# A change to a kernel

A Trainium2 kernel in raw Bass. Each change is traced through the code before it is run; then its result is given, and at the end why.

## The inputs

The reference program's inputs, by name, type and shape:

~~~text
x: float32 [16, 56, 128]
ctx_1024: float32 [16, 1500, 128]
L0_attn_Wqk_t: float32 [128, 128]
L0_attn_Wv_t: float32 [128, 128]
L0_attn_Wo_t: float32 [128, 128]
L0_attn_tau_t: float32 [16, 1, 1]
L0_attn_Wqk_c: float32 [128, 128]
L0_attn_Wv_c: float32 [128, 128]
L0_attn_Wo_c: float32 [128, 128]
L0_attn_tau_c: float32 [8, 1, 1]
L0_attn_ln1_w: float32 [128]
L0_attn_ln1_b: float32 [128]
L0_attn_ln2_w: float32 [128]
L0_attn_ln2_b: float32 [128]
L0_attn_gamma1: float32 [128]
L0_attn_gamma2: float32 [128]
L0_xattn_wq: float32 [128, 128]
L0_xattn_bq: float32 [128]
L0_xattn_wk: float32 [128, 128]
L0_xattn_bk: float32 [128]
L0_xattn_wv: float32 [128, 128]
L0_xattn_bv: float32 [128]
L0_xattn_wo: float32 [128, 128]
L0_xattn_bo: float32 [128]
L0_ffn_gate_w: float32 [8, 128]
L0_ffn_wg: float32 [8, 512, 128]
L0_ffn_wu: float32 [8, 512, 128]
L0_ffn_wd: float32 [8, 128, 512]
~~~

## The kernel

This version passes the check below. Parts that the changes do not touch are left out, as marked.

~~~python
from contextlib import ExitStack
import numpy as np
import concourse.bass as bass
from concourse import mybir
F32 = mybir.dt.float32
F32R = mybir.dt.float32r
ALU = mybir.AluOpType
ACT = mybir.ActivationFunctionType
AX = mybir.AxisListType
B, N, D, S = 16, 56, 128, 1500
H, DH = 16, 8
CH, CD = 8, 16
E, I = 8, 512
EPS = 1e-5
PAIRS = B // 2
PITCH = 64
HQ = H * N
HALF = HQ // 2
# ... lines 19 to 22 left out
IT = I // 128
GH = 4
GROUPS = H // GH
SHIFT_ROW = 3 * GH * DH
BLOCK = 32
BLOCKS = D // BLOCK
# ... lines 29 to 32 left out
class Steps:
    def __init__(self, engine, sem):
        self.engine, self.sem, self.n = engine, sem, 0
    def mark(self, instruction):
        instruction.then_inc(self.sem, 1)
        self.n += 1
# ... lines 39 to 41 left out
        self.engine = engine
        return self
def shape_constants():
    row = np.arange(128)
    ident = np.eye(128)
    head = (row[:, None] // DH == np.arange(H)[None, :]) * 1.0
    den = (row[:, None] == 32 * (row[None, :] // 32) + 16) * 1.0
# ... lines 49 to 55 stand in the diff
    for name, a in parts.items():
        at[name] = (n, a.shape[1])
        lots.append(a.astype(np.float32))
        n += a.shape[1]
    return np.concatenate(lots, axis=1), at
def build(nc, x_in, ctx_in, mats_in, rows_in, cols_in, gate_in, consts_in, const_at, wgu_in, wd_in, out):
    ctx = ExitStack()
    with ctx:
        def sb(name, shape, dt=F32):
            return ctx.enter_context(nc.sbuf_tensor(name, shape, dt))
        def sem(name):
            return ctx.enter_context(nc.semaphore(name))
        PS = ctx.enter_context(nc.psum_tensor("PS", [128, 8, 512], F32))
        X = sb("X", [128, PAIRS, D])
        mats = sb("mats", [128, len(MATS), D])
        rows = sb("rows", [128, len(ROWS), D])
# ... lines 72 to 74 left out
        MAT = {n: mats[:, k, :] for k, n in enumerate(MATS)}
        ROW = {n: rows[:, k, :] for k, n in enumerate(ROWS)}
        COL = {n: cols[:, k:k + 1] for k, n in enumerate(COLS)}
        C = {n: consts[:, a:a + w] for n, (a, w) in const_at.items()}
# ... lines 79 to 195 left out
        def read_values(dve, b, j, c, bank=MISC):
# ... lines 197 to 199 left out
            nc.vector.tensor_tensor(
# ... lines 201 to 203 left out
                .broadcast_to([KR, 4, H // 2, 2 * DH]), ALU.add).then_inc(v_ready, 1)
# ... lines 205 to 209 left out
        with s1:
# ... lines 211 to 283 left out
            with nc.Block() as block:
                @block.sync
                def _(sp):
                    sp.dma_start(X[:, :, :], x_in).then_inc(x_loaded, 16)
                    sp.dma_start(consts[:, :], consts_in).then_inc(consts_loaded, 16)
                    sp.dma_start(cols[:, :], cols_in).then_inc(consts_loaded, 16)
                    sp.dma_start(rows[:, :, :], rows_in).then_inc(consts_loaded, 16)
                    sp.dma_start(mats[:, :, :], mats_in).then_inc(weights_loaded, 16)
                    sp.dma_start(gate[:, :], gate_in).then_inc(weights_loaded, 16)
# ... lines 293 to 295 left out
                def _(pool):
# ... lines 297 to 332 left out
                    nc.gpsimd.memset(gram_left[PITCH // 2:PITCH, :, :], 0.0).then_inc(left_filled, 1)
# ... lines 334 to 338 left out
                def _(act):
# ... lines 340 to 346 left out
                    for c in range(2):
                        act.wait_ge(qk_projected, c + 1)
                        nc.scalar.copy(qkT[:, c * 512:(c + 1) * 512], PS[:, 6 + c, :]).then_inc(qk_read, 1)
# ... lines 350 to 402 left out
                    for c in range(2):
                        act.wait_ge(vc_projected, c + 1)
                        nc.scalar.copy(qkT[:, c * 512:(c + 1) * 512], PS[:, 6 + c, :]).then_inc(vc_ready, 1)
                    for c in range(2):
                        act.wait_ge(gram_shift, c + 1)
                        part = attn[:, 8 * c:8 * c + 8, :]
                        nc.scalar.activation(part, part, ACT.Exp, scale=-1.0).then_inc(gram_exp, 1)
# ... lines 410 to 415 left out
                def _(dve):
# ... lines 417 to 431 left out
                    def scale_tokens(c):
                        part = slice(c * 512, (c + 1) * 512)
# ... lines 434 to 458 left out
                    def normalise(p, j):
                        dve.wait_ge(exp_ready, p + 1)
                        tile = by_head(probs[:, p % PROBS, :])
                        nc.vector.tensor_reduce(out=row_sum[:, j, :], in_=tile, axis=AX.X, op=ALU.add).then_inc(sum_done, 1)
# ... lines 463 to 506 left out
                    for c in range(2):
                        part, least = attn[:, 8 * c:8 * c + 8, :], gmin[:, 8 * c:8 * c + 8]
# ... lines 509 to 517 left out
                    for c in range(2):
                        part, total = attn[:, 8 * c:8 * c + 8, :], gsum[:, 8 * c:8 * c + 8]
# ... lines 520 to 537 left out
                def _(pe):
# ... lines 539 to 542 left out
                                last = nc.tensor.transpose(PS[:, c, 128 * p:128 * p + 128], Y[:, 4 * c + p, :], C["ident"])
# ... lines 544 to 644 left out
                    for b in range(B):
# ... lines 646 to 651 left out
                        for q in range(BLOCKS):
                            own = slice(BLOCK * q, BLOCK * q + BLOCK)
# ... lines 654 to 661 left out
                    for c in range(2):
                        pe.wait_ge(gram_ready, c + 1)
                        for g in range(8 * c, 8 * c + 8):
                            for q in range(BLOCKS):
                                own = slice(BLOCK * q, BLOCK * q + BLOCK)
# ... lines 667 to 694 left out
        with s2, s3:
# ... lines 696 to 715 left out
            def bank_turns():
                bank_of, uses = {}, 0
                for t in range(KT):
                    first, second, third = max_chunks(t)
# ... lines 720 to 735 left out
            q_all = sb2("q_all", [128, B * PITCH])
            Y2 = q_all[:, :].rearrange("p (a d) -> p a d", a=PAIRS)
            q_hi = sb2("q_hi", [128, B * PITCH], F32R)
# ... lines 739 to 748 left out
            UNITS, LAG, RING3 = 2 * IT, 3, 4
            PT, HP = 2 * N, PAIRS // 2
            BN = B * N
            s2.close()
            def sb3(name, shape, dt=F32):
                return s3.enter_context(nc.sbuf_tensor(name, shape, dt))
            logit = sb3("logit", [PT, PAIRS, E])
            weight = sb3("weight", [PT, PAIRS, E])
# ... lines 757 to 766 stand in the diff
            d_hi = sb3("d_hi", [128, 2, IT, D], F32R)
            d_lo = sb3("d_lo", [128, 2, IT, D], F32R)
            next_hi = sb3("next_hi", [128, 2, HALF], F32R)
# ... lines 770 to 776 stand in the diff
            w_hi = [[k_hi[:, j, I * side:I * side + I] for side in range(2)] for j in range(2)]
            w_lo = [[k_lo[:, j, I * side:I * side + I] for side in range(2)] for j in range(2)]
            xw = [k_full[:, HALF * c:HALF * c + HALF] for c in range(2)]
            xw_hi = [[k_hi[:, c, 2 * I:2 * I + HALF] for c in range(2)], [next_hi[:, c, :] for c in range(2)]]
            xw_lo = [[k_lo[:, c, 2 * I:2 * I + HALF] for c in range(2)], [next_lo[:, c, :] for c in range(2)]]
# ... lines 782 to 796 left out
            weights_turned = sem("weights_turned")
            rows_copied = sem("rows_copied")
# ... lines 799 to 803 left out
            gate_done = sem("gate_done")
            gated_ready = sem("gated_ready")
            up_done = sem("up_done")
            hidden_ready = sem("hidden_ready")
            hidden_rounded = sem("hidden_rounded")
# ... lines 809 to 814 stand in the diff
            stored = sem("stored")
            NORM_GROUPS = [(0, range(0, HP)), (1, range(HP, PAIRS - 1)), (1, range(PAIRS - 1, PAIRS))]
            FREE = [index for index in TURNING_BANKS if index != BANK_OF["out", 0]]
            NORM_BANKS = [FREE[0], FREE[1], FREE[1]]
            ROUTE_BANKS, ROWS_BANKS, SPREAD_BANKS = [FREE[0], FREE[1]], [FREE[1], FREE[1]], [FREE[0], FREE[1]]
# ... lines 820 to 822 left out
            def gate_turn(e, k):
                if isinstance(e, int) and e < 2:
                    return IT * (2 * (k // IT) + e) + k % IT
                return UNITS * e + k
            def use_bank(j, use):
                return PS[:, 2 + (len(UP_USES) * j + UP_USES.index(use)) % 4, 0:HALF]
            def spread_bank(e, j, c):
                if isinstance(e, int) and e == 0:
                    return PS[:, SPREAD_BANKS[c], 0:HALF]
                return use_bank(1 - j, ("spread", c))
            def use_released(e, use):
                kind, n = use
                return (hidden_split, UNITS * e + n + 1) if kind == "up" else (xw_ready, 2 * (e + 1) + n + 1)
# ... lines 836 to 877 left out
            with nc.Block() as block:
                @block.sync
                def _(sp):
                    def load_stack(b, j):
                        if isinstance(b, int) and b < 2:
                            sp.wait_ge(k_lo_ready, KC * (b + 1))
                        else:
                            sp.wait_ge(s_done, KT * (b - 1))
                        for q, part in enumerate((k_hi, k_lo, k_hi)):
                            for g in range(GROUPS):
                                sp.dma_start(k_stack[32 * q:32 * q + 32, j, g, :].bitcast(F32),
                                             part[32 * g:32 * g + 32, j, :].bitcast(F32)).then_inc(stack_loaded[j], 16)
# ... lines 890 to 895 left out
                    def load_shift(b, j, a):
                        sp.wait_ge(rows_ready, 2 * b + a + 1)
# ... lines 898 to 901 left out
                    sp.wait_ge(q_first, 1)
                    load_copies(slice(0, 2), first_copies_loaded)
                    sp.wait_ge(ones_ready, 1)
                    sp.dma_start(k_stack[SHIFT_ROW:SHIFT_ROW + 1, :, :, :].rearrange("p j g k -> p (j g) k").bitcast(F32),
                                 ones_row.unsqueeze(1).broadcast_to([1, 2 * GROUPS, S])).then_inc(ones_loaded, 16)
                    for a in range(2):
                        load_shift(0, 0, a)
                    sp.wait_ge(v_projected, KC)
                    load_ctx(sp, 2, 0)
                    sp.wait_ge(q_rest, 1)
                    load_copies(slice(2, B), copies_loaded)
                    def period(b, j, u):
# ... lines 914 to 916 left out
                        if exists(b + 3, B):
                            sp.wait_ge(v_projected, KC * (b + 2))
                            load_ctx(sp, b + 3, 1 - j)
                        if exists(b + 1, B):
                            load_shift(b + 1, 1 - j, 1)
                        if isinstance(b, int) and b == B - 3:
                            for e in range(2):
                                load_gate_up(sp, e, e)
                                load_down(sp, e, e)
                    pipelined(sp, period, B)
                    def load_expert(e, j, u):
                        if exists(e + 2, E):
                            sp.wait_ge(down_split, e + 1)
                            load_gate_up(sp, e + 2, j)
                            load_down(sp, e + 2, j)
                    load_expert(0, 0, 0)
                    other_experts(sp, load_expert)
                    for c in range(2):
                        sp.wait_ge(summed, c + 1)
                        sp.dma_start(out[:, HP * c:HP * c + HP, :], X[:, HP * c:HP * c + HP, :]).then_inc(stored, 16)
                    sp.wait_ge(stored, 32)
                @block.gpsimd
                def _(pool):
                    layernorm_power(pool, 3, slice(0, 1))
                    pool.wait_ge(rstd_ready, 4)
                    nc.gpsimd.memset(ones_row, 1.0).then_inc(ones_ready, 1)
                    pool.wait_ge(ones_ready, 1)
                    layernorm_power(pool, 4, slice(1, PAIRS))
# ... lines 945 to 950 left out
                    def blocks(b, j):
                        q = q_hi[:, :].bitcast(F32).rearrange("p (b n) -> p b n", n=PITCH)[:, bass.ds(b, 1), 0:N]
                        nc.gpsimd.tensor_tensor(q_block_hi[:, j, :].rearrange("p (h n) -> p h n", h=H),
                                                q.broadcast_to([128, H, N]),
                                                C["head"].unsqueeze(2).broadcast_to([128, H, N]), ALU.mult
                                                ).then_inc(q_blocks, 1)
                    def stack_queries(b, j):
                        lay = [SHIFT_ROW, GROUPS, GH, N]
                        own = C["quarter"][0:SHIFT_ROW, :].unsqueeze(1).unsqueeze(3).broadcast_to(lay)
                        nc.gpsimd.tensor_tensor(
                            q_stack[0:SHIFT_ROW, j, :].rearrange("p (g h n) -> p g h n", g=GROUPS, h=GH),
                            q_copies[:, :, bass.ds(b, 1), :].bitcast(F32).broadcast_to(lay), own, ALU.mult
# ... lines 963 to 967 left out
                    rest = slice(2 * PITCH, B * PITCH)
                    nc.gpsimd.tensor_tensor(q_all[:, rest], q_all[:, rest], q_hi[:, rest].bitcast(F32), ALU.subtract
# ... lines 970 to 972 left out
                    nc.gpsimd.tensor_tensor(X[:, :, :], X[:, :, :], ROW["bo"].unsqueeze(1).broadcast_to([128, PAIRS, D]),
                                            ALU.add).then_inc(o_scaled, 1)
# ... lines 975 to 986 left out
                    def split_gate_up(e, j, side, rounded, split):
                        pool.wait_ge(rounded, e + 1)
                        nc.gpsimd.tensor_tensor(w_lo[j][side], w_gate_up[:, j, I * side:I * side + I],
                                                w_hi[j][side].bitcast(F32), ALU.subtract).then_inc(split, 1)
                    def split_down(e, j):
                        pool.wait_ge(down_rounded, e + 1)
                        nc.gpsimd.tensor_tensor(d_lo[:, j, :, :], w_down[:, j, :, :],
                                                d_hi[:, j, :, :].bitcast(F32), ALU.subtract).then_inc(down_split, 1)
                    def split_weighted(e, j, c):
                        pool.wait_ge(xw_rounded, 2 * e + c + 1)
                        nc.gpsimd.tensor_tensor(xw_lo[j][c], xw[c], xw_hi[j][c].bitcast(F32), ALU.subtract
# ... lines 998 to 1003 stand in the diff
                    split_down(0, 0)
                    layernorm_power(pool, 6, slice(PAIRS - 1, PAIRS))
                    split_weighted(0, 0, 1)
                    pool.wait_ge(y3_turned, 3)
                    nc.gpsimd.memset(outT[:, :, N:PITCH], 0.0).then_inc(out_cleared, 1)
# ... lines 1009 to 1020 left out
                def _(act):
                    def copy_y2(c, dst, src):
                        act.wait_ge(y2_turned, c + 1)
                        nc.scalar.copy(dst, src).then_inc(y2_copied, 1)
                    read_keys(act, 1, 1, 0, 0, FIRST_KEY_BANKS[0])
                    copy_y2(0, T[:, 0:2 * PITCH], PS[:, 1, 0:2 * PITCH])
# ... lines 1027 to 1029 left out
                    for p in range(1, PAIRS):
                        last = nc.scalar.activation(Y2[:, p, :], X[:, p, :], ACT.Identity, bias=mean_shift[:, p:p + 1],
# ... lines 1032 to 1036 left out
                    for c, part in enumerate(REST):
# ... lines 1038 to 1041 left out
                        nc.scalar.copy(q_hi[:, part], q_all[:, part]).then_inc(q_rounded, 1)
# ... lines 1043 to 1048 left out
                    def exps(b, t):
# ... lines 1050 to 1052 left out
                        nc.scalar.activation(P[:, t % RING, :].rearrange("p (a n) -> p a n", a=2),
                                             PS[0:KR, 2 * (t % 2):2 * (t % 2) + 2, 0:HALF], ACT.Exp).then_inc(p_ready, 1)
                    def copy_sums(b):
                        act.wait_ge(pv_done, KT * (b + 1))
                        act.wait_ge(o_scaled, b + 1)
                        nc.scalar.copy(heads_sum[:, :], OSUM).then_inc(o_copied, 1)
                    for a in range(2):
                        negate_rows(0, 0, 0, a)
                    def round_gate_up(e, j, u, side, rounded):
                        act.wait_ge(gate_up_loaded[j], 16 * (u + 1))
                        nc.scalar.copy(w_hi[j][side], w_gate_up[:, j, I * side:I * side + I]).then_inc(rounded, 1)
                    def exp_weights(c):
                        act.wait_ge(route_shifted, c + 1)
                        own = weight[:, HP * c:HP * c + HP, :]
                        nc.scalar.activation(own, own, ACT.Exp).then_inc(route_exp, 1)
# ... lines 1068 to 1086 left out
                    def round_down(e, j, u):
                        act.wait_ge(down_loaded[j], 16 * (u + 1))
                        nc.scalar.copy(d_hi[:, j, :, :], w_down[:, j, :, :]).then_inc(down_rounded, 1)
                    def round_weighted(e, j, c):
                        act.wait_ge(xw_ready, 2 * e + c + 1)
                        nc.scalar.copy(xw_hi[j][c], xw[c]).then_inc(xw_rounded, 1)
                    def silu(e, j, k):
                        act.wait_ge(gate_done, gate_turn(e, k) + 1)
                        nc.scalar.activation(gated[:, j, k, :], PS[:, k % 2, 0:HALF], ACT.Silu).then_inc(gated_ready, 1)
                    def round_hidden(e, j, k):
                        act.wait_ge(hidden_ready, UNITS * e + k + 1)
                        if later(e, 1) or k >= RING3:
                            act.wait_ge(down_done, UNITS * e + k - RING3 + 1)
                        nc.scalar.copy(hid_hi[:, k % RING3, :], use_bank(j, ("up", k))).then_inc(hidden_rounded, 1)
                    round_weighted(0, 0, 0)
                    copy_sums(B - 1)
                    silu(0, 0, 0)
                    round_down(0, 0, 0)
                    for k in range(1, IT):
                        silu(0, 0, k)
                    silu(1, 1, 0)
                    round_hidden(0, 0, 0)
                    silu(1, 1, 1)
                    silu(1, 1, 2)
# ... lines 1111 to 1126 stand in the diff
                    round_down(1, 1, 0)
                    round_hidden(0, 0, 5)
                    round_gate_up(2, 0, 1, 0, gate_rounded)
# ... lines 1130 to 1139 stand in the diff
                                    round_gate_up(e + 1, 1 - j, u if j == 0 else u + 1, 1, up_rounded)
                                if k == 3:
                                    round_weighted(e + 1, 1 - j, 0)
                                if k == 4:
                                    act.wait_ge(down_done, UNITS * e)
                                    round_down(e + 1, 1 - j, u if j == 0 else u + 1)
                                if k == 7:
                                    round_weighted(e + 1, 1 - j, 1)
# ... lines 1148 to 1158 stand in the diff
                    step.mark(take_stats(X, range(1)))
                    step.wait()
                    join_stats(range(1))
                    take_stats(X, range(1, 4))
                    dve.wait_ge(rstd_ready, 4)
                    nc.vector.tensor_scalar(Y2[:, 0, :], X[:, 0, :], moments[:, 0, 0:1], rstd[:, 0:1], ALU.subtract, ALU.mult
                                            ).then_inc(y2_ready, 1)
                    step.mark(take_stats(X, range(4, PAIRS)))
                    step.wait()
                    join_stats(range(1, PAIRS))
                    first = slice(0, 2 * PITCH)
                    dve.wait_ge(q_projected, 1)
                    step.mark(nc.vector.tensor_scalar(q_all[:, first], PS[:, 0, first], COL["bq"], DH ** -0.5,
                                                      ALU.add, ALU.mult))
                    step.wait()
                    step.mark(nc.vector.tensor_copy(q_hi[:, first], q_all[:, first]))
                    step.wait()
                    for a in range(2):
                        heads = slice(H // 2 * a, H // 2 * a + H // 2)
                        lay = [128, H // 2, N]
                        nc.vector.tensor_tensor(q_block_hi[:, 0, HALF * a:HALF * a + HALF].rearrange("p (h n) -> p h n", n=N),
                                                q_hi[:, 0:N].bitcast(F32).unsqueeze(1).broadcast_to(lay),
                                                C["head"][:, heads].unsqueeze(2).broadcast_to(lay), ALU.mult
                                                ).then_inc(first_blocks, 1)
                    nc.vector.tensor_tensor(q_all[:, first], q_all[:, first], q_hi[:, first].bitcast(F32), ALU.subtract
                                            ).then_inc(q_first, 1)
                    def take_max(b, j, n):
                        dve.wait_ge(max_scored, QT7 * KC * b + n + 1)
                        nc.vector.tensor_reduce(out=chunk_max[:, n // KC, n % KC:n % KC + 1],
                                                in_=PS[:, max_bank(b, n), 0:KW], axis=AX.X, op=ALU.max
                                                ).then_inc(max_taken, 1)
                    def join_max(b, a):
# ... lines 1191 to 1194 left out
                        nc.vector.tensor_reduce(out=max_turn[:, a, 0:tiles.stop - tiles.start], in_=chunk_max[:, tiles, :],
                                                axis=AX.X, op=ALU.max).then_inc(max_ready, 1)
# ... lines 1197 to 1210 left out
                    def residual(b, j, u):
                        dve.wait_ge(out_done, b + 1)
                        r = slice(PITCH * j, PITCH * j + N)
                        nc.vector.tensor_tensor(X[r, bass.ds(u, 1), :], X[r, bass.ds(u, 1), :],
                                                OUT2[r, :].unsqueeze(1), ALU.add).then_inc(x2_ready, 1)
# ... lines 1216 to 1224 left out
                    def copy_turned(g):
# ... lines 1226 to 1228 left out
                        all_, own = (slice(PT * (p0 - c0), PT * (p1 - c0)) for p0, p1, c0 in
# ... lines 1230 to 1234 left out
                        nc.vector.tensor_tensor(T_lo[:, c, own], T3[:, all_], T_hi[:, c, own].bitcast(F32), ALU.subtract
                                                ).then_inc(t_split, 1)
                    def route(c):
                        half = slice(HP * c, HP * c + HP)
                        each, all_pairs = [PT, HP, E], [PT, HP, E, E]
                        own, parts = weight[:, half, :], weight_parts[:, half, :]
                        dve.wait_ge(routed, c + 1)
                        nc.vector.tensor_copy(logit[:, half, :], PS[0:PT, ROUTE_BANKS[c], 0:HP * E]
                                              .rearrange("p (a e) -> p a e", e=E)).then_inc(logits_read, 1)
                        dve.wait_ge(logits_read, c + 1)
                        step.mark(nc.vector.tensor_reduce(out=best[:, :], in_=logit[:, half, :], axis=AX.X, op=ALU.max))
                        step.wait()
                        nc.vector.tensor_tensor(own, logit[:, half, :], best[:, :].unsqueeze(2).broadcast_to(each), ALU.subtract
                                                ).then_inc(route_shifted, 1)
                        one, two = (logit[:, half, :].unsqueeze(a).broadcast_to(all_pairs) for a in (2, 3))
                        step.mark(nc.vector.tensor_tensor(ties[:, :, :, :], one, two, ALU.is_equal))
                        nc.vector.tensor_tensor(beats[:, :, :, :], one, two, ALU.is_gt)
                        step.wait()
                        before = C["before"][0:PT].rearrange("p (e f) -> p e f", e=E).unsqueeze(1).broadcast_to(all_pairs)
                        step.mark(nc.vector.tensor_tensor(ties[:, :, :, :], ties[:, :, :, :], before, ALU.mult))
                        step.wait()
                        step.mark(nc.vector.tensor_tensor(beats[:, :, :, :], beats[:, :, :, :], ties[:, :, :, :], ALU.add))
                        step.wait()
                        step.mark(nc.vector.tensor_reduce(out=rank[:, :, :], in_=beats[:, :, :, :], axis=AX.X, op=ALU.add))
                        step.wait()
                        dve.wait_ge(route_exp, c + 1)
                        step.mark(nc.vector.scalar_tensor_tensor(own, rank[:, :, :], 2.0, own, ALU.is_lt, ALU.mult))
                        step.wait()
                        step.mark(nc.vector.tensor_reduce(out=weight_sum[:, :], in_=own, axis=AX.X, op=ALU.add))
                        step.wait()
                        step.mark(nc.vector.reciprocal(weight_sum[:, :], weight_sum[:, :]))
# ... lines 1266 to 1277 stand in the diff
                            dve.wait_ge(xw_split, 2 * (e - 1) + c + 1)
                        dve.wait_ge(spread, 2 * e + c + 1)
                        nc.vector.tensor_tensor(xw[c], spread_bank(e, j, c), T3[:, c * HALF:(c + 1) * HALF], ALU.mult
                                                ).then_inc(xw_ready, 1)
                    def last_period(t):
                        if t == 0:
                            copy_turned(0)
                            for e in range(2):
                                pick(e, e)
                        if t == 5:
                            route(0)
                        if t == 8:
# ... lines 1290 to 1296 stand in the diff
                    take_chunks(1, 1, range(AHEAD))
                    def period(b, j, u):
                        for t in range(KT):
                            first, second, third = max_chunks(t)
                            mb, mj = max_batch(b, j, t)
                            if exists(mb, B):
                                take_chunks(mb, mj, first)
# ... lines 1304 to 1329 left out
                    def multiply(e, j, k):
                        dve.wait_ge(gated_ready, gate_turn(e, k) + 1)
                        dve.wait_ge(up_done, UNITS * e + k + 1)
                        bank_ = use_bank(j, ("up", k))
                        nc.vector.tensor_tensor(bank_, gated[:, j, k, :], bank_, ALU.mult).then_inc(hidden_ready, 1)
                    def split_hidden(e, j, k):
                        dve.wait_ge(hidden_rounded, UNITS * e + k + 1)
                        nc.vector.tensor_tensor(hid_lo[:, k % RING3, :], use_bank(j, ("up", k)), hid_hi[:, k % RING3, :].bitcast(F32),
                                                ALU.subtract).then_inc(hidden_split, 1)
                    dve.wait_ge(x2_ready, B)
                    norm_stats(range(PAIRS - 1, PAIRS))
                    multiply(0, 0, 0)
                    dve.wait_ge(rstd_ready, 7)
                    norm_pairs(2)
                    split_hidden(0, 0, 0)
                    copy_turned(2)
# ... lines 1346 to 1356 stand in the diff
                        if k > IT:
                            split_hidden(0, 0, k - 1)
                        if k == 5:
                            weigh_tokens(1, 1, 1)
                        if k == 6:
                            pick(2, 0)
                    def expert(e, j, u):
                        for k in range(UNITS):
                            multiply(e, j, k)
                            if k >= 1:
                                split_hidden(e, j, k - 1)
                            else:
                                split_hidden(e - 1, 1 - j, UNITS - 1)
                            if exists(e + 1, E) and k in (2, 5):
                                weigh_tokens(e + 1, 1 - j, (2, 5).index(k))
                            if k == 6 and exists(e + 2, E):
# ... lines 1373 to 1383 stand in the diff
                    def first_key(c):
                        project_keys(pe, 1, 1, 0, c, FIRST_KEY_BANKS[c])
                    first_key(0)
                    first_key(1)
                    pe.wait_ge(y2_ready, 1)
                    nc.tensor.transpose(PS[:, 1, 0:2 * PITCH], Y2[:, 0, :], C["ident"]).then_inc(y2_turned, 1)
                    pe.wait_ge(y2_copied, 1)
                    nc.tensor.matmul(PS[:, 0, 0:2 * PITCH], MAT["wq"], T[:, 0:2 * PITCH], start=True, stop=True
# ... lines 1392 to 1394 left out
                    def turn_rest():
                        pe.wait_ge(k_ready, 2 * KC)
                        for c, pairs in enumerate((range(1, 4), range(4, PAIRS))):
                            pe.wait_ge(y2_rest, c + 1)
                            for p in pairs:
                                last = nc.tensor.transpose(PS[:, 6 + c, 128 * (p % 4):128 * (p % 4) + 128], Y2[:, p, :],
                                                           C["ident"])
                            last.then_inc(y2_turned, 1)
                    def project_rest():
                        for c, part in enumerate(REST):
                            pe.wait_ge(y2_copied, c + 2)
                            nc.tensor.matmul(PS[:, 0:2, :].rearrange("p a n -> p (a n)")[:, part], MAT["wq"], T[:, part],
# ... lines 1407 to 1430 left out
                    def turn_max(b, a):
# ... lines 1432 to 1436 left out
                        nc.tensor.transpose(turn_bank(b, a)[:, 0:128], max_turn[:, a, :], C["ident"]).then_inc(max_turned, 1)
# ... lines 1438 to 1471 left out
                    def project_out(b, j):
                        pe.wait_ge(o_scaled, b + 2)
                        take_bank(BANK_OF["out", 0], (x2_ready, b + 1))
                        for n in range(4):
                            last = nc.tensor.matmul(OUT2[PITCH * j:PITCH * j + N, :], heads_out2[:, N * n:N * n + N],
# ... lines 1477 to 1493 left out
                    def turn_group(g):
                        pe.wait_ge(y3_ready, g + 1)
                        take_bank(NORM_BANKS[g], (y3_copied, g + 1))
                        for i, p in enumerate(NORM_GROUPS[g][1]):
                            last = nc.tensor.transpose(PS[:, NORM_BANKS[g], 128 * i:128 * i + 128], Y3[:, p, :], C["ident"])
                        last.then_inc(y3_turned, 1)
                    def route_logits(c):
                        pe.wait_ge(y3_copied, (1, 3)[c])
                        take_bank(ROUTE_BANKS[c], (logits_read, c + 1))
                        for i in range(HP):
                            p = HP * c + i
                            last = nc.tensor.matmul(PS[0:PT, ROUTE_BANKS[c], E * i:E * i + E], T3[:, PT * p:PT * p + PT],
                                                    gate[:, :], start=True, stop=True)
# ... lines 1507 to 1516 stand in the diff
                        if isinstance(e, int) and e == 0:
                            pe.wait_ge(rows_copied, c + 1)
                            take_bank(SPREAD_BANKS[c], (xw_ready, c + 1))
                        if c == 0:
                            pe.wait_ge(pick_ready, e + 1)
                        nc.tensor.matmul(spread_bank(e, j, c), pick_now[:, j, :], weight_rows[:, c, :], start=True, stop=True
                                         ).then_inc(spread, 1)
                    def last_period(t):
# ... lines 1525 to 1529 left out
                        if t == 9:
                            turn_weights(0)
                        if t == 11:
                            spread_weights(0, 0, 0)
                    def period(b, j, u):
# ... lines 1535 to 1537 left out
                        for t in range(KT):
                            first, second, third = max_chunks(t)
                            mb, mj = max_batch(b, j, t)
                            scores(b, j, u, t)
                            if exists(mb, B):
                                for n in first:
# ... lines 1544 to 1579 left out
                    def gates(e, j, k):
                        c, t = k // IT, k % IT
                        turn = gate_turn(e, k)
                        if k == 0:
                            pe.wait_ge(gate_split, e + 1)
                        if isinstance(e, int) and e == 0:
                            pe.wait_ge(t_split, (1, 3)[c])
                        if later(turn, 2):
                            pe.wait_ge(gated_ready, turn - 1)
                        w = slice(128 * t, 128 * t + 128)
                        three_passes(PS[:, k % 2, 0:HALF], w_hi[j][0][:, w], w_lo[j][0][:, w], T_hi[:, c, :], T_lo[:, c, :]
                                     ).then_inc(gate_done, 1)
# ... lines 1592 to 1597 left out
                    def spread_next(e, j, c):
                        take_use(e, ("spread", c))
                        spread_weights(e + 1, 1 - j, c)
                    def up(e, j, k):
                        c, t = k // IT, k % IT
# ... lines 1603 to 1607 left out
                        w = slice(128 * t, 128 * t + 128)
                        three_passes(use_bank(j, ("up", k)), w_hi[j][1][:, w], w_lo[j][1][:, w], xw_hi[j][c], xw_lo[j][c]
                                     ).then_inc(up_done, 1)
                    def down(e, j, k, first=False, final=False):
                        c, t = k // IT, k % IT
                        if k == 0:
                            pe.wait_ge(down_split, e + 1)
                        pe.wait_ge(hidden_split, UNITS * e + k + 1)
                        three_passes(PS[:, 6 + c, 0:HALF], d_hi[:, j, t, :], d_lo[:, j, t, :], hid_hi[:, k % RING3, :], hid_lo[:, k % RING3, :],
                                     first and t == 0, final and t == IT - 1, skip_group_check=True).then_inc(down_done, 1)
                    for w in range(QUAD):
                        weigh(B - 1, 1, KT - QUAD + w)
                    gates(0, 0, 0)
                    denominators(B - 1)
                    for k in range(1, IT):
                        gates(0, 0, k)
                    project_out(B - 1, 1)
                    for k in range(IT):
                        gates(1, 1, k)
                        up(0, 0, k)
                        if k == 1:
                            turn_group(2)
# ... lines 1630 to 1645 stand in the diff
                        if k == IT:
                            spread_next(0, 0, 1)
                        if k == UNITS - 2:
                            down(0, 0, IT, True)
                    def expert(e, j, u):
                        stop = isinstance(e, int) and e == E - 1
                        for k in range(UNITS):
                            if k >= LAG:
                                down(e, j, k - LAG, False, stop)
                            else:
                                down(e - 1, 1 - j, UNITS + k - LAG)
                            if exists(e + 1, E):
                                if k in (2, 5):
                                    spread_next(e, j, (2, 5).index(k))
                                gates(e + 1, 1 - j, k)
                            up(e, j, k)
                    other_experts(pe, expert)
                    def turn_out(c):
                        pe.wait_ge(out_copied, c + 1)
                        if c == 0:
# ... lines 1666 to 1678 stand in the diff
    f = np.float32
    x = np.zeros((128, PAIRS, D), f)
    for e in range(2):
        x[PITCH * e:PITCH * e + N] = a["x"][e::2].transpose(1, 0, 2)
    wo_t = a["L0_xattn_wo"].T.reshape(2, 4, 2, DH, D)
    wo = np.zeros((2, 2, 4, 32, D), f)
# ... lines 1685 to 1687 left out
    wo = wo.reshape(4, 128, D)
    mats = [a["L0_attn_" + n] for n in MATS[:6]] + [a["L0_xattn_" + n].T for n in MATS[6:9]] + list(wo)
    mats = np.ascontiguousarray(np.stack(mats, axis=1))
    rows = np.stack([a["L0_attn_gamma1"], a["L0_attn_gamma2"], a["L0_xattn_bv"], a["L0_xattn_bo"]])
    rows = np.ascontiguousarray(np.broadcast_to(rows, (128, 4, D)))
    cols = np.stack([a["L0_attn_ln1_w"], a["L0_attn_ln1_b"], a["L0_attn_ln2_w"], a["L0_attn_ln2_b"],
                     a["L0_xattn_bq"], a["L0_xattn_bk"],
                     np.repeat(a["L0_attn_tau_t"].reshape(H), DH), np.repeat(a["L0_attn_tau_c"].reshape(CH), CD)], axis=1)
    wgu = np.concatenate([a["L0_ffn_wg"].transpose(0, 2, 1), a["L0_ffn_wu"].transpose(0, 2, 1)], axis=2)
    wd = a["L0_ffn_wd"].reshape(E, D, IT, 128).transpose(0, 3, 2, 1)
    return {"x_in": x, "ctx_in": np.ascontiguousarray(a["ctx_1024"].transpose(0, 2, 1)), "mats_in": mats, "rows_in": rows,
            "cols_in": np.ascontiguousarray(cols), "gate_in": np.ascontiguousarray(a["L0_ffn_gate_w"].T),
            "consts_in": shape_constants()[0], "wgu_in": np.ascontiguousarray(wgu), "wd_in": np.ascontiguousarray(wd)}
def program(nc, arrays):
    args = {k: nc.dram_tensor(k, v.shape, mybir.dt.from_np(v.dtype), kind="ExternalInput").ap() for k, v in arrays.items()}
    out = nc.dram_tensor("out", (128, PAIRS, D), F32, kind="ExternalOutput").ap()
# ... lines 1704 to 1712 left out
    return np.ascontiguousarray(np.stack(halves, axis=0).transpose(2, 0, 1, 3)).reshape(B, N, D)
~~~

## The check

Each version is built for the chip and then run in the instruction-level simulator with its race detector on. The run must end, and the outputs must be finite and agree with the reference within bounds. A version can fail by a data race, a semaphore race, a deadlock, NaN or inf, wrong values, a read of memory that it has not written, or a refusal by the build. The simulator fills memory that was never written with NaN and refuses most reads of bytes that still belong to an earlier tile.

## Change 1, to the kernel above

~~~diff
--- before.py
+++ after.py
@@ -49,7 +49,7 @@
     quarter = (row[:, None] // DH % 4 == np.arange(4)[None, :]) * 1.0
     block = np.where(row[:, None] % BLOCK // CD == np.arange(BLOCK)[None, :] // CD, 0.0, OFF_BLOCK)
     before = np.broadcast_to((np.arange(E)[None, :] < np.arange(E)[:, None]) * 1.0, (128, E, E)).reshape(128, -1)
-    pick = (row[:, None] % E == np.arange(E)[None, :]) * 1.0
+    pick = ((row[:, None] % E == np.arange(E)[None, :]) & (row[:, None] < 2 * E)) * 1.0
     parts = {"ident": ident, "den": den, "block": block,
              "ones": np.ones((128, 128)), "head": head, "quarter": quarter, "before": before, "pick": pick}
     at, lots, n = {}, [], 0
@@ -757,10 +757,10 @@
             rank = sb3("rank", [PT, HP, E])
             best = sb3("best", [PT, HP])
             weight_sum = sb3("weight_sum", [PT, HP])
-            weight_parts = sb3("weight_parts", [PT, PAIRS, 2 * E], F32R)
+            weight_parts = sb3("weight_parts", [PT, PAIRS, 128])
             beats = sb3("beats", [PT, HP, E, E])
             ties = sb3("ties", [PT, HP, E, E])
-            weight_rows = sb3("weight_rows", [2 * E, 2, HALF], F32R)
+            weight_rows = sb3("weight_rows", [128, 2, HALF], F32R)
             gated = sb3("gated", [128, 2, UNITS, HALF])
             hid_hi = sb3("hid_hi", [128, RING3, HALF], F32R)
             hid_lo = sb3("hid_lo", [128, RING3, HALF], F32R)
@@ -770,7 +770,7 @@
             next_lo = sb3("next_lo", [128, 2, HALF], F32R)
             T_hi = sb3("T_hi", [128, 2, HALF], F32R)
             T_lo = sb3("T_lo", [128, 2, HALF], F32R)
-            pick_now = sb3("pick_now", [2 * E, 2, D], F32R)
+            pick_now = sb3("pick_now", [128, 2, D], F32R)
             outT = sb3("outT", [128, B, PITCH])
             Y3 = T[:, :].rearrange("p (a d) -> p a d", a=PAIRS)
             T3 = ctxT[:, 0, 0:BN]
@@ -809,6 +809,7 @@
             hidden_split = sem("hidden_split")
             down_done = sem("down_done")
             out_cleared = sem("out_cleared")
+            parts_cleared = sem("parts_cleared")
             out_copied = sem("out_copied")
             out_turned = sem("out_turned")
             summed = sem("summed")
@@ -998,6 +999,7 @@
                                                 ).then_inc(xw_split, 1)
                     split_gate_up(0, 0, 0, gate_rounded, gate_split)
                     split_gate_up(0, 0, 1, up_rounded, up_split)
+                    nc.gpsimd.memset(weight_parts[:, :, 2 * E:], 0.0).then_inc(parts_cleared, 1)
                     layernorm_power(pool, 5, slice(0, PAIRS - 1))
                     split_weighted(0, 0, 0)
                     split_gate_up(1, 1, 0, gate_rounded, gate_split)
@@ -1111,16 +1113,19 @@
                     round_hidden(0, 0, 1)
                     silu(1, 1, 3)
                     exp_weights(1)
-                    for k in range(IT, UNITS):
-                        silu(0, 0, k)
-                    for k in range(IT, UNITS):
-                        silu(1, 1, k)
-                        if k == IT + 1:
-                            act.wait_ge(weights_turned, 2)
-                            nc.scalar.copy(weight_rows[:, 1, :], PS[0:2 * E, ROWS_BANKS[1], 0:HALF]).then_inc(rows_copied, 1)
+                    silu(0, 0, IT)
+                    silu(0, 0, IT + 1)
                     round_hidden(0, 0, 2)
+                    act.wait_ge(weights_turned, 2)
+                    nc.scalar.copy(weight_rows[:, 1, :], PS[:, ROWS_BANKS[1], 0:HALF]).then_inc(rows_copied, 1)
+                    silu(0, 0, IT + 2)
+                    round_hidden(0, 0, 3)
+                    silu(0, 0, IT + 3)
+                    silu(1, 1, IT)
+                    silu(1, 1, IT + 1)
                     round_weighted(0, 0, 1)
-                    round_hidden(0, 0, 3)
+                    silu(1, 1, IT + 2)
+                    silu(1, 1, IT + 3)
                     round_gate_up(1, 1, 0, 1, up_rounded)
                     round_weighted(1, 1, 0)
                     round_hidden(0, 0, 4)
@@ -1130,10 +1135,17 @@
                     round_hidden(0, 0, 6)
                     round_weighted(1, 1, 1)
                     round_hidden(0, 0, 7)
+                    def copy_out(c):
+                        act.wait_ge(out_cleared, 1)
+                        act.wait_ge(down_done, UNITS * (E - 1) + IT * (c + 1))
+                        nc.scalar.copy(outT[:, B // 2 * c:B // 2 * c + B // 2, 0:N],
+                                       PS[:, 6 + c, 0:HALF].rearrange("p (b n) -> p b n", n=N)).then_inc(out_copied, 1)
                     def expert(e, j, u):
                         for k in range(UNITS):
                             if exists(e + 1, E):
                                 silu(e + 1, 1 - j, k)
+                            elif k == UNITS - 1:
+                                copy_out(0)
                             round_hidden(e, j, k)
                             if exists(e + 1, E):
                                 if k == 0:
@@ -1148,11 +1160,7 @@
                             if k == 5 and exists(e + 2, E):
                                 round_gate_up(e + 2, j, u + 1, 0, gate_rounded)
                     other_experts(act, expert)
-                    act.wait_ge(out_cleared, 1)
-                    for c in range(2):
-                        act.wait_ge(down_done, UNITS * (E - 1) + IT * (c + 1))
-                        nc.scalar.copy(outT[:, B // 2 * c:B // 2 * c + B // 2, 0:N],
-                                       PS[:, 6 + c, 0:HALF].rearrange("p (b n) -> p b n", n=N)).then_inc(out_copied, 1)
+                    copy_out(1)
                 @block.vector
                 def _(dve):
                     step = steps_of["dve"].again(dve)
@@ -1266,12 +1274,12 @@
                         step.wait()
                         step.mark(nc.vector.tensor_tensor(own, own, weight_sum[:, :].unsqueeze(2).broadcast_to(each), ALU.mult))
                         step.wait()
-                        step.mark(nc.vector.tensor_copy(parts[:, :, 0:E], own))
+                        step.mark(nc.vector.tensor_copy(parts[:, :, 0:E].bitcast(F32R), own))
                         step.wait()
-                        nc.vector.tensor_tensor(parts[:, :, E:2 * E], own, parts[:, :, 0:E].bitcast(F32), ALU.subtract
+                        nc.vector.tensor_tensor(parts[:, :, E:2 * E], own, parts[:, :, 0:E], ALU.subtract
                                                 ).then_inc(weights_ready, 1)
                     def pick(e, j):
-                        nc.vector.tensor_copy(pick_now[:, j, :], C["pick"][0:2 * E, bass.ds(e, 1)].broadcast_to([2 * E, D])
+                        nc.vector.tensor_copy(pick_now[:, j, :], C["pick"][:, bass.ds(e, 1)].broadcast_to([128, D])
                                               ).then_inc(pick_ready, 1)
                     def weigh_tokens(e, j, c):
                         if later(e, 1):
@@ -1290,7 +1298,7 @@
                             copy_turned(1)
                         if t == 10:
                             dve.wait_ge(weights_turned, 1)
-                            nc.vector.tensor_copy(weight_rows[:, 0, :], PS[0:2 * E, ROWS_BANKS[0], 0:HALF]).then_inc(rows_copied, 1)
+                            nc.vector.tensor_copy(weight_rows[:, 0, :], PS[:, ROWS_BANKS[0], 0:HALF]).then_inc(rows_copied, 1)
                         if t == 11:
                             weigh_tokens(0, 0, 0)
                     take_chunks(0, 0, range(QT7 * KC))
@@ -1346,11 +1354,10 @@
                     multiply(0, 0, 1)
                     route(1)
                     split_hidden(0, 0, 1)
-                    multiply(0, 0, 2)
+                    for k in range(2, IT):
+                        multiply(0, 0, k)
+                        split_hidden(0, 0, k)
                     weigh_tokens(0, 0, 1)
-                    split_hidden(0, 0, 2)
-                    multiply(0, 0, 3)
-                    split_hidden(0, 0, 3)
                     weigh_tokens(1, 1, 0)
                     for k in range(IT, UNITS):
                         multiply(0, 0, k)
@@ -1373,11 +1380,11 @@
                                 pick(e + 2, j)
                     other_experts(dve, expert)
                     split_hidden(E - 1, 1, UNITS - 1)
-                    for c in range(2):
-                        dve.wait_ge(out_turned, c + 1)
-                        part = X[:, HP * c:HP * c + HP, :]
-                        nc.vector.tensor_tensor(part, part, PS[:, c, :].rearrange("p (a d) -> p a d", d=D), ALU.add
-                                                ).then_inc(summed, 1)
+                    for i, (c, first, last_) in enumerate(((0, 0, HP), (1, 0, HP // 2), (1, HP // 2, HP))):
+                        dve.wait_ge(out_turned, i + 1)
+                        part = X[:, HP * c + first:HP * c + last_, :]
+                        nc.vector.tensor_tensor(part, part, PS[:, (0, 1, 2)[i], D * first:D * last_].rearrange(
+                            "p (a d) -> p a d", d=D), ALU.add).then_inc(summed, 1)
                 @block.tensor
                 def _(pe):
                     pe.wait_ge(v_ready, KC)
@@ -1507,10 +1514,12 @@
                         last.then_inc(routed, 1)
                     def turn_weights(c):
                         pe.wait_ge(weights_ready, c + 1)
+                        if c == 0:
+                            pe.wait_ge(parts_cleared, 1)
                         take_bank(ROWS_BANKS[c], (rows_copied, c + 1))
                         for i in range(HP):
-                            last = nc.tensor.matmul(PS[0:2 * E, ROWS_BANKS[c], PT * i:PT * i + PT],
-                                                    weight_parts[:, HP * c + i, :].bitcast(F32), C["ident"][0:PT, 0:PT],
+                            last = nc.tensor.matmul(PS[:, ROWS_BANKS[c], PT * i:PT * i + PT],
+                                                    weight_parts[:, HP * c + i, :], C["ident"][0:PT, 0:PT],
                                                     start=True, stop=True)
                         last.then_inc(weights_turned, 1)
                     def spread_weights(e, j, c):
@@ -1630,16 +1639,16 @@
                         if k == 2:
                             route_logits(1)
                     down(0, 0, 0, True)
+                    gates(0, 0, IT)
+                    gates(0, 0, IT + 1)
+                    turn_weights(1)
+                    gates(0, 0, IT + 2)
+                    gates(0, 0, IT + 3)
+                    spread_weights(0, 0, 1)
                     for k in range(IT, UNITS):
-                        gates(0, 0, k)
-                    for k in range(IT, IT + 2):
                         gates(1, 1, k)
-                    turn_weights(1)
-                    for k in range(IT + 2, UNITS):
-                        gates(1, 1, k)
-                    spread_weights(0, 0, 1)
-                    for k in range(1, IT):
-                        down(0, 0, k, True)
+                        if k > IT:
+                            down(0, 0, k - IT, True)
                     spread_next(0, 0, 0)
                     for k in range(IT, UNITS):
                         up(0, 0, k)
@@ -1666,13 +1675,16 @@
                             pe.wait_ge(gated_ready, UNITS * E)
                         for b in range(8 * c, 8 * c + 8):
                             p = b // 2 % 4
-                            last = nc.tensor.matmul(PS[PITCH * (b % 2):PITCH * (b % 2) + PITCH, c, 128 * p:128 * p + 128],
+                            bank_ = c + (b >= 12)
+                            last = nc.tensor.matmul(PS[PITCH * (b % 2):PITCH * (b % 2) + PITCH, bank_, 128 * p:128 * p + 128],
                                                     outT[:, b, :], C["ident"], start=True, stop=True)
-                        last.then_inc(out_turned, 1)
+                            if b in (7, 11, 15):
+                                last.then_inc(out_turned, 1)
                     for k in range(UNITS - LAG, UNITS):
                         down(E - 1, 1, k, False, True)
                         if k == UNITS - LAG:
                             turn_out(0)
+                    pe.wait_ge(hidden_split, UNITS * E)
                     turn_out(1)
 def lay_out(a):
     a = {k: np.asarray(v) for k, v in a.items()}
~~~

### Trace

1. Hunks in diff order.
 - The `pick` constant is masked to rows below 16.
 - `weight_parts` becomes [112, 8, 128] F32 (4096 B per partition, was 512). `weight_rows` and `pick_now` go to 128 partitions.
 - New semaphore `parts_cleared`, and a Pool memset of columns 16:128 of `weight_parts`.
 - ACT tail: silu, round_hidden and the `weight_rows` copy are reordered; `copy_out(0)` moves inside the last expert, `copy_out(1)` after it.
 - DVE: `parts` bitcast, `pick` on 128 rows, full-height `weight_rows` copy, multiply/split reordered, final add in three pieces instead of two.
 - PE: `turn_weights` waits `parts_cleared` and writes 128 rows; gates, `turn_weights(1)`, `spread_weights(0, 0, 1)` and downs are reordered; `turn_out` uses banks 0, 1, 2 with three `out_turned` increments; new wait on `hidden_split`.

2. New width of the routing matmuls. Are all 128 rows defined? `weight_parts[:, HP * c + i, :]` is [112, 128]: columns 0:8 and 8:16 come from `route`, and 16:128 from the memset. `turn_weights(0)` has `pe.wait_ge(parts_cleared, 1)`, and `turn_weights(1)` is later on PE. The output is 128 rows by 4·112 = 448 columns, one bank. Rows 16..127 become zeros, `weight_rows` copies all of them, and `pick_now` is zero there. Products of 0·0 add nothing. K=128, M=128, N=448 is legal. Both halves are rounded to F32R, the second now at the `weight_rows` copy. Values hold.

3. Can the memset hold up its own consumer? It sits on Pool after two `split_gate_up` calls and before `layernorm_power(pool, 5, ...)`. It has no wait of its own, and its neighbours' waits are unchanged, so it adds no cycle in the printed lines.

4. Overlay. s3 is allocated after `s2.close()`, and tensors after `weight_parts` move up 3584 B. Assuming `q_all` and `q_hi` come first in s2 (0..8192), `weight_parts` runs over about 672..4768. The Pool code that reads `q_hi` in `blocks` precedes the memset on Pool. The rest of the s2 list (lines 739 to 748) is left out, so where `T_hi` and `pick_now` land cannot be settled. No finding rests on it.

5. Tail order, for deadlock. `gate_turn` numbers the turns 0-3 (expert 0), 4-7 (expert 1), 8-11 (expert 0, k 4-7), 12-15 (expert 1, k 4-7). PE issues gates in that order and ACT issues silu in that order.
 - First trip: `gates(0, 0, IT)` is turn 8 and needs `gated_ready` 7, given by `silu(1, 1, 2)`.
 - Middle: turn 9 needs 8, given by `silu(1, 1, 3)`. Then `turn_weights(1)` needs `weights_ready` 2, from `route(1)`, which needs `exp_weights(1)`; ACT issues that before `silu(0, 0, IT)`. ACT then does `round_hidden(0, 0, 2)`, needing `hidden_ready` 3: DVE reaches `multiply(0, 0, 2)` right after `split_hidden(0, 0, 1)`. ACT's wait for `weights_turned` 2 needs only PE through turn 9.
 - Turn 10 needs 9 and turn 11 needs 10, given by silu 4 and 5 of expert 0, both issued before the `weights_turned` wait. `spread_weights(0, 0, 1)` needs `rows_copied` 2, already copied.
 - `round_weighted(0, 0, 1)` needs `xw_ready` 2, from `weigh_tokens(0, 0, 1)` after `split_hidden(0, 0, 3)`, whose `hidden_rounded` 4 precedes it on ACT. Turns 14 and 15 need `gated_ready` 13 and 14, from silu 4 and 5 of expert 1, also earlier.
 The sequence advances to the end.

6. Ring slots: `round_hidden(0, 0, 4)` still waits `down_done` 1. The downs of k = 1, 2, 3 now follow gates of expert 1 and need `hidden_split` 2, 3, 4, all produced by the new DVE loop without waiting on later PE work.

7. `copy_out(0)` at k == 7 of expert 7 waits `down_done` 7·8 + 4 = 60. PE issues `down(7, 1, 3)` in its k = 6 trip, before `up(7, 1, 7)`. That down needs `hidden_split` 60, and ACT has already issued the matching roundings. Bank 6 is finished by then, since later downs write bank 7. `copy_out(1)` waits 64. No cycle, and no bank shared.

8. Final transposes. c = 0: b 0..7 go to bank 0, increment at b = 7. c = 1: b 8..11 go to bank 1 columns 0:256, increment at b = 11; b 12..15 go to bank 2 columns 256:512, increment at b = 15. Does bank 2 still hold an up result? `pe.wait_ge(hidden_split, UNITS * E)` waits for all 64 reads of the use banks. DVE pieces: i = 0 reads bank 0 for pairs 0..3; i = 1 reads bank 1 columns 0:256 for pairs 4, 5; i = 2 reads bank 2 columns 256:512 for pairs 6, 7. Indices agree, and the different banks let PE and DVE overlap.

9. Who consumes the third piece? DVE now increments `summed` three times: 1 for pairs 0..3, 2 for pairs 4..5, 3 for pairs 6..7. The SP code is not in the diff: `for c in range(2): sp.wait_ge(summed, c + 1)` then `sp.dma_start(out[:, HP * c:HP * c + HP, :], X[:, HP * c:HP * c + HP, :])`. At c = 0 it waits 1 and stores pairs 0..3: right. At c = 1 it waits 2 and stores pairs 4..7, while the add on pairs 6..7 is announced only by `summed` = 3. Nothing else on SP waits for DVE; `stored` counts only DMAs. The DVE add `part = X[:, 6:8, :]` can be waiting on `out_turned` 3 or running while the DMA reads those bytes. The Trainium skill's overview states that engines run in parallel and synchronise only through semaphores, so no order exists between the third write and the DMA read. Formerly the second increment covered all of pairs 4..7.

10. Weighing. Routing width, tail order and banks close on printed lines; part of the s3 overlay is unseen. The final store is unordered with the last DVE add on `X[:, 6:8, :]` on every schedule. Stale finite output could follow too, but a race detector should report the unordered pair first. The forecast is a data race on `X`.

Verdict before the run: it fails with a data race (chance of passing: 3 in 100).

### Result

The version failed with a data race.

~~~text
RaceCondition: Single-core race (core 0)
READ(X) without proper synchronization with prior op WRITE(X) which is DVE instruction #850, but this READ is only synchronized with DVE instructions through #849. The current op is SDMA packets on HWDGE queue of SP (qSPDynamicHW) engines 0,1,2,3,4,5,6,7,8,9,10,11,12,13,14,15 (#368 on engine 0).
Prior Instruction I-3677 : DVE TensorTensor wait:S[out_turned]>=3 out=[dt.float32@X_set+768:[[1024, 128], [1, 256]]] in=[dt.float32@X_set+768:[[1024, 128], [1, 256]], dt.float32@PS_set+1280:[[4096, 128], [1, 256]]] op=AluOpType.add  update:S[summed]++1
Current Instruction I-1506 :  SP DMACopy wait:S[summed]>=2 out=[dt.float32@out_set+512:[[1024, 128], [1, 512]]] in=[dt.float32@X_set+512:[[1024, 128], [1, 512]]] queue=qSPDynamicHW mode=Copy oob_is_err=True cce_op=AluOpType.bypass single_packet=False ant_dge_precooked=True  update:S[stored]+=16
~~~

## Trying a fix

Step 9 found this fault: the unordered write at X_set+768 is its pairs 6 and 7, DVE instruction #850, whose `summed` increment is the third, while SP's second DMA from X_set+512 waits `summed` >= 2 and reaches only #849.

~~~diff
--- before.py
+++ after.py
@@ -934,5 +934,5 @@
                     other_experts(sp, load_expert)
                     for c in range(2):
-                        sp.wait_ge(summed, c + 1)
+                        sp.wait_ge(summed, 2 * c + 1)
                         sp.dma_start(out[:, HP * c:HP * c + HP, :], X[:, HP * c:HP * c + HP, :]).then_inc(stored, 16)
                     sp.wait_ge(stored, 32)
~~~

The waits become 1 and 3: the first store follows the add on pairs 0 to 3, the second follows all three adds. DVE makes exactly three increments, none of which needs a store, so no deadlock is added, and `stored` still ends at 32. The remaining risk is a wrong value that the race hid, in the widened routing or the left-out overlay. Chance of passing: 94 in 100.

The patched version passed the check.

The pass confirms that the second store needed the third `summed` increment, and the widened routing gave values within bounds; the patched version was not run on a chip. It cures the fault: the waits are now 1 and 3. It keeps the three adds. One DMA still stores pairs 4 to 7, so pairs 4 and 5 cannot be stored before the add on pairs 6 and 7. Three stores, one for each add, with `stored` awaited at 48, would allow that.

## Why change 1 failed

The rule that decides the case is from the Trainium skill's overview: engines run in parallel and synchronise only through semaphores. Before the change there were two adds and two stores, and the second increment covered all of pairs 4 to 7. A chip could store pairs 6 and 7 without their last addition; this was not run on a chip.

The trace in hindsight. Step 9 decided it. Step 5's "already copied" is false: of ACT's increments, `gates(0, 0, IT + 3)` waits only for `gated_ready` 10, from `silu(0, 0, IT + 1)`, which ACT issues before the `weight_rows` copy; `pe.wait_ge(rows_copied, c + 1)` orders it. Step 6's "all produced by the new DVE loop" is false: `hidden_split` 2 comes from `split_hidden(0, 0, 1)` before that loop, which gives 3 and 4. Neither slip creates a deadlock. Two sentences are too broad, without consequence: step 8's "all 64 reads of the use banks" counts only the `split_hidden` reads, the last of each up result, and step 9's "Nothing else on SP waits for DVE" holds for the final stores only, since SP waits for DVE's `q_first` near its start. Step 4 rested on left-out lines. Step 10's "close on printed lines" is too broad as well: the body of `take_bank`, which `turn_weights` and `spread_weights` call, and part of `up` are left out, so the tail order was not fully shown. The patched version, which differs only in one SP wait, settles its overlay doubt for the simulator.

To carry over. When a producer's work is split into more pieces that increment one semaphore, recount what each value now covers, and check every consumer's wait against the bytes it reads, including consumers the diff leaves untouched.
